# A change to a kernel

A Trainium2 kernel in raw Bass. Each change is traced through the code before it is run; then its result is given, and at the end why.

## The inputs

From the reference program:

~~~python
kernel_name = 'mk_adaln_d1_jaxref_r4_9f3fa3'
~~~

The reference program's inputs, by name, type and shape:

~~~text
L0_attn_x: float32 [1, 4096, 256]
L0_attn_mem: float32 [64, 256]
L0_attn_wq: float32 [256, 256]
L0_attn_wk: float32 [256, 256]
L0_attn_wv: float32 [256, 256]
L0_attn_wo: float32 [256, 256]
L0_attn_w1: float32 [1024, 256]
L0_attn_b1: float32 [1024]
L0_attn_w2: float32 [256, 1024]
L0_attn_b2: float32 [256]
L0_attn_lin1: float32 [256, 256]
L0_attn_lin2: float32 [256, 256]
L0_attn_alpha: float32 []
L0_attn_theta: float32 []
L0_ffn_wg: float32 [64, 256]
L0_ffn_shared_w1: float32 [1536, 256]
L0_ffn_shared_w2: float32 [256, 768]
L0_ffn_expert_w1: float32 [64, 1536, 256]
L0_ffn_expert_w2: float32 [64, 256, 768]
L0_c: float32 [1, 256]
L0_wmod: float32 [256, 1536]
~~~

## The kernel

This version passes the check below. Parts that the changes do not touch are left out, as marked.

~~~python
import math
from contextlib import ExitStack
import concourse.bass as bass
from concourse import mybir
F32 = mybir.dt.float32
F32R = mybir.dt.float32r
BF16 = mybir.dt.bfloat16
I32 = mybir.dt.int32
U32 = mybir.dt.uint32
ALU = mybir.AluOpType
ACT = mybir.ActivationFunctionType
AX = mybir.AxisListType.X
P = 128
D = 256
DC = D // P
HID = 1024
HC = HID // P
# ... lines 18 to 20 left out
TOKENS = 4096
TILES = TOKENS // P
CH = 512
TPC = CH // P
CHUNKS = TOKENS // CH
E = 64
TOPK = 8
HELD = 3
FFN = 768
FC = FFN // P
CAP = 160
CAP_B = CAP - P
HALF = CAP // 2
ROW = D + E + 1
# ... lines 35 to 39 left out
def wait_past(engine, sem, value):
    if isinstance(value, int) and value <= 0:
        return
    engine.wait_ge(sem, value)
def wait_apart(engine, sem, value, passed):
    engine.wait_ge(sem, value)
    engine.sem_inc(passed, 1)
# ... lines 47 to 66 left out
def inverse_sqrt(dve, done, calls, y, var, t):
# ... lines 68 to 76 left out
    for k, op in enumerate(ops):
        op().then_inc(done, 1)
        dve.wait_ge(done, calls * RSQRT_OPS + k + 1)
def shared_buffers(nc, ctx, inner):
    def sb(where, name, shape, dt=F32):
        return where.enter_context(nc.sbuf_tensor(name, shape, dt))
    return {
        "mod": sb(ctx, "mod", [P, 6, D]),
        "ident": sb(ctx, "ident", [P, P]),
        "early": sb(ctx, "early", [P, HC * CH]),
        "last_row": sb(ctx, "last_row", [P, TPC, ROW]),
        "last_index": sb(ctx, "last_index", [P, TPC, TOPK], U32),
        "w1T": [sb(inner, f"w1T_{part}", [P, DC, HID], F32R) for part in ("high", "low")],
        "w2T": [sb(inner, f"w2T_{part}", [P, HC, D], F32R) for part in ("high", "low")],
        "b1c": sb(inner, "b1c", [P, HC]),
        "b2c": sb(inner, "b2c", [P, DC]),
        "pair": [sb(inner, f"pair_{part}", [P, HC, P], F32R) for part in ("high", "low")],
# ... lines 94 to 96 left out
def cut(pair, *at):
    return tuple(t[at] for t in pair)
def memory_stage(nc, T, buf, psum, S):
    with ExitStack() as ctx:
        def sb(name, shape, dt=F32):
            return ctx.enter_context(nc.sbuf_tensor("a_" + name, shape, dt))
# ... lines 103 to 114 left out
        step = sb("step", [P, 1])
# ... lines 116 to 119 left out
        fill = sb("fill", [P, 2, ROW])
# ... lines 121 to 149 left out
        h = flat(buf["last_row"][:])[:, 0:HID]
        e_sum = flat(buf["last_row"][:])[:, HID:HID + D]
        gp = sb("gp", [P, HID])
        hT = buf["pair"]
# ... lines 154 to 174 left out
        LAST = TILES
        def tiles(eng, body):
            for n in range(4):
                body(n, n, n // 2)
            with eng.Fori(1, TILES // 4) as i:
                for q in range(4):
                    body(i * 4 + q, q, i * 2 + q // 2)
            body(LAST, 0, LAST // 2)
        slots = T["slots"].rearrange("(e r) d -> r e d", e=E)
        CLEARED = E // (TILES // 2)
        def known(n, least):
            return not isinstance(n, int) or n >= least
# ... lines 187 to 190 left out
        def _(sp):
# ... lines 192 to 218 left out
            def step(n, p):
                sp.wait_ge(S("xn"), n) if known(n, 1) else sp.wait_ge(S("xm"), 1)
                sp.dma_start(x_in[p][:], x_rows[bass.ds((n + 1) * P, P), :]).then_inc(S(f"x_in{p}"), 16)
                keep_xT(n)
                keep_swaT(n - 1)
# ... lines 224 to 231 left out
            def clear_slots(i):
                part = bass.ds(i * CLEARED, CLEARED)
                for half, rows in enumerate((P, CAP_B)):
                    sp.dma_start(slots[half * P:half * P + rows, part, :],
                                 fill[0:rows, half, :].unsqueeze(1).to_broadcast([rows, CLEARED, ROW]))\
                        .then_inc(S("slots_out"), 16)
            step(0, 0)
# ... lines 239 to 241 left out
            step(1, 1)
# ... lines 243 to 246 left out
            step(2, 0)
# ... lines 248 to 252 left out
            with sp.Fori(1, TILES // 2 - 1) as i:
                step(i * 2 + 1, 1)
                clear_slots(i)
                step(i * 2 + 2, 0)
# ... lines 257 to 270 left out
        def _(pool):
# ... lines 272 to 305 left out
            pool.tensor_copy(fill[:, :, D + E:ROW].bitcast(I32), slot_id[:].unsqueeze(2)).then_inc(S("fill"), 1)
# ... lines 307 to 310 left out
            def sums(m):
                pool.wait_ge(S("dz"), 2 * m + 2)
                if m is LAST:
# ... lines 314 to 316 left out
            def body(n, q, pairs):
                pool.wait_ge(S("xm_high"), n + 1)
                wait_past(pool, S("dW_mm"), 4 * n - 8)
                pool.tensor_tensor(xms[q][1][:], xm[:], xms[q][0][:].bitcast(F32), ALU.subtract)\
                    .then_inc(S("xm_low"), 1)
                if known(n, 2):
                    if not known(n, 3):
                        pool.wait_ge(S("d_zero"), 1)
                    sums(n - 2)
                pool.wait_ge(S("prec"), n + 1)
                pool.tensor_tensor(prob[:], prob[:], prec[:].unsqueeze(2).to_broadcast([P, HEADS, 2 * P]),
                                   ALU.mult).then_inc(S("prob"), 1)
                pool.wait_ge(S("sg"), n + 1)
                if known(n, 1):
                    wait_past(pool, S("hT_mm"), 2 * n)
                    wait_past(pool, S("h_low"), n)
                    pool.tensor_tensor(h[:], zb[:], sg[:], ALU.mult).then_inc(S("h"), 1)
                pool.wait_ge(S("om"), n + 1)
                pool.wait_ge(S("h"), n + 1)
                pool.tensor_tensor(om[:], h[:], om[:], ALU.mult).then_inc(S("h_om"), 1)
                pool.wait_ge(S("h_om"), n + 1)
                wait_past(pool, S("dz"), 2 * n)
                pool.tensor_tensor(gp[:], om[:], sg[:], ALU.add).then_inc(S("gp"), 1)
                if not known(n, 1):
                    weight_low(6, "w2n_low", dW2, w2n)
                pool.wait_ge(S("e"), n + 1)
                wait_past(pool, S("e_sum"), n)
                pool.tensor_tensor(e_sum[:], e_sum[:], e[:], ALU.add).then_inc(S("e_sum"), 1)
                if known(n, 1) and not known(n, 2):
                    pool.wait_ge(S("stats"), 4)
                    pool.memset(dz_sum[:], 0.0).then_inc(S("d_zero"), 1)
            tiles(pool, body)
# ... lines 349 to 351 left out
        def _(act):
# ... lines 353 to 357 left out
            def turned(n):
# ... lines 359 to 362 left out
                wait_past(act, S("z_mm"), 2 * n)
# ... lines 364 to 378 left out
            def dz_high(m, pm):
                if m is LAST:
# ... lines 381 to 386 left out
                elif not known(m, 2):
                    act.wait_ge(S("stats"), CHUNKS)
# ... lines 389 to 394 left out
            def body(n, q, pairs):
# ... lines 396 to 431 left out
                if n is not LAST:
# ... lines 433 to 441 left out
                for g in range(2):
                    act.wait_ge(S("hT_mm"), 2 * n + g + 1)
                    wait_past(act, S("pred_mm"), n)
                    act.copy(flat(hT[0][:, 4 * g:4 * g + 4, :]), bank(3 + g)).then_inc(S("hT_high"), 1)
                if n is not LAST:
# ... lines 447 to 471 left out
            tiles(act, body)
# ... lines 473 to 475 left out
            act.copy(flat(hT[0][:]), first_xT(buf)).then_inc(S("xT_first_high"), 1)
# ... lines 477 to 486 left out
        def _(dve):
# ... lines 488 to 523 left out
            def turned_low(n):
                dve.wait_ge(S("xT_high"), n + 1)
                wait_past(dve, S("z_mm"), 2 * n)
# ... lines 527 to 561 left out
            def body(n, q, pairs):
# ... lines 563 to 590 left out
                for g in range(2):
                    dve.wait_ge(S("z_mm"), 2 * n + g + 1)
# ... lines 593 to 615 left out
                if n is not LAST:
# ... lines 617 to 622 left out
                if first:
# ... lines 624 to 626 left out
                    dve.tensor_scalar(step[:], theta[:], -1.0, None, ALU.mult).then_inc(S("rates"), 1)
                for g in range(2):
# ... lines 629 to 632 left out
                    dve.tensor_tensor(flat(hT[1][:, 4 * g:4 * g + 4, :]), bank(3 + g),
                                      flat(hT[0][:, 4 * g:4 * g + 4, :]).bitcast(F32), ALU.subtract)\
# ... lines 635 to 638 left out
                if n is not LAST:
# ... lines 640 to 642 left out
                if first:
# ... lines 644 to 647 left out
                    dve.tensor_scalar(b2row[:], b2row[:], step[:, 0:1], None, ALU.mult).then_inc(S("b2row"), 1)
# ... lines 649 to 651 left out
                elif known(n, 3) and not known(n, 4):
                    deviations(1, range(1, CHUNKS))
# ... lines 654 to 657 left out
                dve.scalar_tensor_tensor(out=e[:], in0=bank(7, D), scalar=step[:, 0:1], in1=b2row[:],
# ... lines 659 to 672 left out
            tiles(dve, body)
            error_low(LAST, 0)
            dve.wait_ge(S("xT_first_high"), 1)
            dve.tensor_tensor(flat(hT[1][:]), first_xT(buf), flat(hT[0][:]).bitcast(F32), ALU.subtract)\
# ... lines 677 to 689 left out
            for b, at in ((b1c, slice(0, HC)), (b2c, slice(HC, HC + DC))):
                dve.scalar_tensor_tensor(out=b[:], in0=b[:], scalar=keep[:, 0:1], in1=psum[3][:, at],
# ... lines 692 to 695 left out
        def _(pe):
# ... lines 697 to 740 left out
            def gradient_w1(b, tiles, banks):
                pe.wait_ge(S("xm_low"), b - 1 + len(tiles))
                pe.wait_ge(S("dz_low"), 2 * (b - 1 + len(tiles)))
                for j in range(4):
                    yield j
                    for t, at in enumerate(tiles):
                        ins = mm_split(nc, bank(banks[j]),
                                       cut(xms[at], slice(None), slice((j // 2) * P, (j // 2 + 1) * P)),
                                       cut(dzs[t], slice(None), slice((j % 2) * CH, (j % 2 + 1) * CH)),
                                       t == 0, at == tiles[-1])
# ... lines 751 to 772 left out
            def hidden_layer(n, g, ks):
                for k in ks:
                    ins = mm_split(nc, bank(5 + g), cut(xTs, slice(None), k, slice(None)),
                                   cut(w1T, slice(None), k, slice(g * CH, (g + 1) * CH)), k == 0, k == DC - 1)
                if ks[-1] == DC - 1:
                    ins.then_inc(S("z_mm"), 1)
            def body(n, q, pairs):
# ... lines 780 to 838 left out
                if n is not LAST:
# ... lines 840 to 855 left out
                for k in range(HC):
# ... lines 857 to 860 left out
                    ins = mm_split(nc, bank(7, D), cut(hT, slice(None), k, slice(None)),
                                   cut(w2T, slice(None), k, slice(None)), k == 0, k == HC - 1)
# ... lines 863 to 870 left out
            tiles(pe, body)
            def last_w1(at, t, first, last):
                for j in range(4):
                    ins = mm_split(nc, bank(3 + j),
                                   cut(xms[at], slice(None), slice((j // 2) * P, (j // 2 + 1) * P)),
# ... lines 876 to 913 left out
            for j in range(HC):
                mm(psum[3][:, j:j + 1], dz_sum[:, j * P:(j + 1) * P], ones[:, 0:1], True, True)
            for j in range(DC):
                ins = mm(psum[3][:, HC + j:HC + j + 1], e_sum[:, j * P:(j + 1) * P], ones[:, 0:1], True, True)
            ins.then_inc(S("db_mm"), 1)
def token_stage(nc, T, buf, psum, S):
    with ExitStack() as ctx:
        def sb(name, shape, dt=F32):
            return ctx.enter_context(nc.sbuf_tensor("b_" + name, shape, dt))
# ... lines 923 to 928 left out
        s2T = split("s2T", [P, FC, D])
        before = sb("before", [P, P], BF16)
# ... lines 931 to 937 left out
        hidden = buf["early"][:].rearrange("p (j n) -> p j n", j=HC)
        h2 = split("h2", [P, HC, CH])
# ... lines 940 to 948 left out
        hm = sb("hm", [P, TPC, D])
        hT = sb("hT", [P, DC, CH])
        hTs = split("hT", [P, DC, CH])
# ... lines 952 to 956 left out
        top = sb("top", [P, TPC, TOPK])
        rest = sb("rest", [P, TPC, E])
        chosen = sb("chosen", [P, TPC, E])
        chosen_b = sb("chosen_b", [P, TPC, E], BF16)
        wsum = sb("wsum", [P, TPC])
        wrec = sb("wrec", [P, TPC])
        rank = sb("rank", [P, TPC, E])
# ... lines 964 to 971 stand in the diff
            return nc.tensor.matmul(out, lhsT, rhs, start=first, stop=last, skip_group_check=True)
        def wide(a, n):
            return a.unsqueeze(2).to_broadcast([P, TPC, n])
        def rows_of(a):
            return a.unsqueeze(1).to_broadcast([P, TPC, D])
        def block_of(a, k):
            return a[:, :, k * P:(k + 1) * P]
        def by_tile(a):
            return a.rearrange("p (t n) -> p t n", t=TPC)
        gT, sil, gTs = hidden, [hidden[:, FC + p, :] for p in range(2)], h2
# ... lines 982 to 988 stand in the diff
        s2_raw = hidden[:, 0:FC // 2, :].rearrange("p j n -> p (j n)")
        base = g2
        x_rows = T["x"].rearrange("(c t p) d -> p (c t) d", p=P, t=TPC)
        xT_tiles = T["xT"].rearrange("(c t p) d -> p (c t) d", p=P, t=TPC)
        swaT_tiles = T["swaT"].rearrange("(c t p) d -> p (c t) d", p=P, t=TPC)
        out_rows = T["out"][0:TOKENS, :].rearrange("(c t p) d -> p (c t) d", p=P, t=TPC)
        BANK_Z = range(8)
        BANK_FIRST = [3, 4, 5, 6] + W2T_AT
        BANK_SH = [2, 3, 4, 5, 6, 7, 0, 1, 2, 3, 4, 5]
        BANK_LAST = [3, 4, 2, 1, 7, 0, 5, 6, 3, 4, 2, 1]
        BANK_END = [2, 3, 4, 5, 0, 1, 6, 7, 2, 3, 4, 5]
        LAST = CHUNKS - 1
        LIST = 16 * TPC * TOPK
        block = ctx.enter_context(nc.Block())
        @block.sync
        def _(sp):
            def tiles(c):
                return bass.ds(c * TPC, TPC)
            def load_xT(c):
                wait_past(sp, S("xT_low"), c - 1)
                sp.dma_start(xT[:], xT_tiles[:, tiles(c), :]).then_inc(S("xT_in"), 16)
# ... lines 1010 to 1030 left out
            with sp.Fori(1, CHUNKS - 2) as c:
                load_xT(c + 2)
                load_swaT(c + 1)
                store(c)
                load(c + 1)
            load_swaT(CHUNKS - 1)
            store(CHUNKS - 2)
            load(CHUNKS - 1)
            store(CHUNKS - 1)
            sp.wait_ge(S("gT_low"), CHUNKS * FC)
            sp.dma_start(buf["early"][:, 0:DC * 2 * FFN], T["e1T"][0].rearrange("p k f -> p (k f)"))\
              .then_inc(S("w1_first"), 16)
            sp.wait_ge(S("row_out"), (CHUNKS - 1) * LIST)
            sp.wait_ge(S("level0"), 16 * TPC)
            sp.dma_start(first_rows(buf), slot_rows(T, 0)).then_inc(S("x_first"), 16)
            sp.wait_ge(S("base_out"), 16 * (CHUNKS - 1))
            sp.wait_ge(S("w1_first"), 16)
            sp.wait_ge(S("x_first"), 16)
        @block.gpsimd
        def _(pool):
            pool.memset(before[:], 1.0)
            pool.memset(every[:], 1.0)
            pool.memset(carry[:], 0.0).then_inc(S("set"), 1)
            pool.wait_ge(S("set"), 1)
            pool.affine_select(out=before[:], in_=before[:], compare_op=ALU.is_gt, fill=0.0, base=0,
                               pattern=[[1, P]], channel_multiplier=-1)
            pool.iota(slot_base[:], pattern=[[-CAP, E]], base=E * CAP, channel_multiplier=0,
# ... lines 1058 to 1081 stand in the diff
            for k in range(HELD):
                pool.wait_ge(S(f"level{k}"), 16 * TPC)
        @block.scalar
        def _(act):
            def turned_rows(c, banks):
                for g in range(2):
                    act.wait_ge(S("hT_mm"), 2 * c - 1 + g)
                    act.copy(hT[:, :, g * D:(g + 1) * D],
                             bank(banks[g]).rearrange("p (k t) -> p k t", k=DC)).then_inc(S("hT"), 1)
            def late(c):
                act.wait_ge(S("hT"), 2 * c)
                act.copy(flat(hTs[0][:]), flat(hT[:])).then_inc(S("hT_high"), 1)
# ... lines 1094 to 1100 stand in the diff
                act.copy(gTs[0][:, j, :], gT[:, j, :]).then_inc(S("gT_high"), 1)
            def silu(c, banks, j):
                act.wait_ge(S("sh_mm"), (c - 1) * 2 * FC + 2 * j + 1)
                wait_past(act, S("gT"), (c - 1) * FC + max(j - 1, 0))
                act.activation(sil[j % 2], bank(banks[2 * j]), ACT.Silu).then_inc(S("sil"), 1)
            def late_shared(c, banks):
                for j in range(FC):
                    silu(c, banks, j)
                    if j > 0:
                        gT_high(c, j - 1)
                gT_high(c, FC - 1)
            def x_high(c):
# ... lines 1113 to 1119 stand in the diff
                        wait_past(act, S("so_mm"), 2 * (c - 1))
                        act.activation(hidden[:, j, :], bank((BANK_Z if after else BANK_FIRST)[j]), ACT.Silu, bias=b1c[:, j:j + 1])\
                           .then_inc(S("h2"), 1)
                    if j > 0:
                        act.wait_ge(S("h2"), c * HC + j)
                        wait_past(act, S("om_mm"), 2 * c)
                        act.copy(h2[0][:, j - 1, :], hidden[:, j - 1, :]).then_inc(S("h2_high"), 1)
                if after:
                    turned_rows(c, (0, 1))
                    late(c)
                if not after:
                    act.wait_ge(S("s1_in"), 16 * len(s1_raw))
                    for cols, raw in s1_raw:
                        act.copy(s1_flat[0][:, cols], raw).then_inc(S("s1_high"), 1)
# ... lines 1134 to 1140 stand in the diff
                        wait_past(act, S("mT_mm"), 2 * c)
                        if g == 1:
                            wait_past(act, S("base_out"), (c - 1) * 16)
                        act.activation(block_of(dst, m), by_tile(bank(banks[m])), ACT.Sigmoid)\
                           .then_inc(S("gated"), 1)
                if after and more:
                    late_shared(c, BANK_SH)
            body(0, False, True)
# ... lines 1149 to 1158 stand in the diff
            gT_high(LAST, 1)
            for j in (2, 3, 4):
                silu(LAST, BANK_LAST, j)
            gT_high(LAST, 2)
            turned_rows(CHUNKS, (7, 0))
            gT_high(LAST, 3)
            silu(LAST, BANK_LAST, 5)
            gT_high(LAST, 4)
            late(CHUNKS)
            gT_high(LAST, 5)
            act.copy(buf["last_row"][:, :, 0:D], hm_last[:]).then_inc(S("row_x"), 1)
            late_shared(CHUNKS, BANK_END)
        @block.vector
        def _(dve):
            def clamps():
                dve.tensor_scalar(mod[:, 4, :], mod[:, 4, :], 1.0, None, ALU.add)
                clamp = hm
# ... lines 1176 to 1192 left out
            def h2_low(c):
                for g in range(4):
                    dve.wait_ge(S("h2_high"), c * HC + 2 * g + 2)
# ... lines 1196 to 1198 left out
            def scores(c, at):
                lp = bank(at, TPC * E).rearrange("p (t e) -> p t e", t=TPC)
                dve.wait_ge(S("gate_mm"), c)
                dve.tensor_reduce(lmax[:], lp, AX, ALU.max).then_inc(S("lmax"), 1)
                dve.wait_ge(S("lmax"), c)
                dve.tensor_tensor(lg[:], lp, wide(lmax[:], E), ALU.subtract).then_inc(S("lg"), 1)
            def hT_low(c):
                dve.wait_ge(S("hT_high"), c)
                low(flat(hTs[1][:]), flat(hT[:]), flat(hTs[0][:])).then_inc(S("hT_low"), 1)
            def route(c, row):
                dve.wait_ge(S("gate_exp"), c)
                dve.tensor_reduce(gsum[:], gate[:], AX, ALU.add).then_inc(S("gsum"), 1)
                dve.wait_ge(S("gsum"), c)
                dve.reciprocal(grec[:], gsum[:]).then_inc(S("grec"), 1)
                dve.wait_ge(S("grec"), c)
                dve.tensor_tensor(gate[:], gate[:], wide(grec[:], E), ALU.mult).then_inc(S("gate"), 1)
                wait_apart(dve, S("gate"), c, S("passed_dve"))
                for t in range(TPC):
                    ins = dve.max(top[:, t, :], gate[:, t, :])
                ins.then_inc(S("top"), 1)
                wait_apart(dve, S("top"), c, S("passed_dve"))
                for t in range(TPC):
                    dve.match_replace(out=rest[:, t, :], in_to_replace=top[:, t, :], in_values=gate[:, t, :],
                                      imm_value=-1.0)
                dve.tensor_reduce(wsum[:], top[:], AX, ALU.add).then_inc(S("rest"), 1)
                dve.wait_ge(S("rest"), c)
                dve.tensor_scalar(wsum[:], wsum[:], F32_EPS, None, ALU.max)
                dve.tensor_scalar(chosen_b[:], rest[:], 0.0, None, ALU.is_lt)
                dve.tensor_scalar(chosen[:], rest[:], 0.0, None, ALU.is_lt).then_inc(S("chosen"), 1)
                dve.wait_ge(S("chosen"), c)
# ... lines 1229 to 1235 stand in the diff
                for t in range(TPC):
                    wait_past(dve, S("carry"), (c - 1) * TPC + t)
                    dve.tensor_tensor(rank[:, t, :], psum[1][:, D + t * E:D + (t + 1) * E], carry[:], ALU.add)\
                       .then_inc(S("rank"), 1)
                    dve.wait_ge(S("rank"), (c - 1) * TPC + t + 1)
                    dve.tensor_tensor(carry[:], carry[:], psum[1][:, t * E:(t + 1) * E], ALU.add)\
                       .then_inc(S("carry"), 1)
                dve.scalar_tensor_tensor(out=fits[:], in0=rank[:], scalar=float(CAP), in1=chosen[:],
                                         op0=ALU.is_lt, op1=ALU.mult)
                dve.tensor_tensor(slot[:], slot_base[:].unsqueeze(1).to_broadcast([P, TPC, E]), rank[:], ALU.subtract)\
                   .then_inc(S("fits"), 1)
                dve.wait_ge(S("fits"), c)
                dve.tensor_tensor(slot[:], slot[:], fits[:], ALU.mult).then_inc(S("slot"), 1)
                wait_apart(dve, S("slot"), c, S("passed_dve"))
                for t in range(TPC):
                    ins = dve.max(slot8[:, t, :], slot[:, t, :])
# ... lines 1252 to 1258 stand in the diff
                dve.tensor_tensor(g1[:], g1[:], swaT[:], ALU.mult)
                dve.wait_ge(S("gated"), 4 * c + 4)
                dve.tensor_tensor(g2[:], g2[:], om[:], ALU.mult).then_inc(S("parts"), 1)
                dve.wait_ge(S("parts"), c + 1)
                dve.tensor_tensor(g1[:], g1[:], g2[:], ALU.add).then_inc(S("merged"), 1)
            def gT_low(c, j):
                dve.wait_ge(S("gT_high"), (c - 1) * FC + j + 1)
                low(gTs[1][:, j, :], gT[:, j, :], gTs[0][:, j, :]).then_inc(S("gT_low"), 1)
            def gated(c, banks, j):
                dve.wait_ge(S("sil"), (c - 1) * FC + j + 1)
                dve.wait_ge(S("sh_mm"), (c - 1) * 2 * FC + 2 * j + 2)
                wait_past(dve, S("so_mm"), (c - 1) * 2)
                dve.tensor_tensor(gT[:, j, :], bank(banks[2 * j + 1]), sil[j % 2], ALU.mult).then_inc(S("gT"), 1)
            def shared(c, banks):
                for j in range(FC):
# ... lines 1274 to 1276 left out
                gT_low(c, FC - 1)
            def base_rows(c, merges, x2, base=base):
                dve.wait_ge(S("merged"), merges)
                for g in range(2):
                    dve.wait_ge(S("so_mm"), 2 * c - 1 + g)
                    if not isinstance(c, int) or c < CHUNKS:
# ... lines 1283 to 1289 left out
            def residual(c, x2, hm, last):
# ... lines 1291 to 1312 left out
                    wait_past(dve, S("row_x"), c)
                for t in range(TPC):
                    ins = dve.tensor_scalar(hm[:, t, :], x2[:, t, :], moments[:, t, 0:1], rstd[:, t:t + 1],
                                            ALU.subtract, ALU.mult)
                ins.then_inc(S("hn"), 1)
                dve.wait_ge(S("hn"), c + 1)
# ... lines 1319 to 1330 stand in the diff
                        low(s1_flat[1][:, cols], raw, s1_flat[0][:, cols]).then_inc(S("s1_low"), 1)
                    x_low(c + 1)
                for m in range(DC):
                    dve.wait_ge(S("om_mm"), 2 * c + m + 1)
                    wait_past(dve, S("parts"), c)
# ... lines 1336 to 1342 stand in the diff
                if not after:
                    dve.wait_ge(S("s2_high"), 1)
                    low(flat(s2T[1][:]), s2_raw, flat(s2T[0][:])).then_inc(S("s2_low"), 1)
                if more:
                    if after:
                        x_low(c + 1)
                        base_rows(c, c + 1, x2)
                    residual(c, x2, hm, False)
                else:
                    for j in (0, 1):
                        gated(c, BANK_LAST, j)
                    residual(c, x2_last, hm_last, True)
            for g in range(4):
                low(flat(w2T[1][:, 2 * g:2 * g + 2, :]), bank(W2T_AT[g]), flat(w2T[0][:, 2 * g:2 * g + 2, :]))\
# ... lines 1357 to 1366 stand in the diff
            gT_low(LAST, 3)
            scores(CHUNKS, 5)
            gated(LAST, BANK_LAST, 5)
            gT_low(LAST, 4)
            hT_low(CHUNKS)
            gT_low(LAST, 5)
            route(CHUNKS, buf["last_row"])
            slots_of(CHUNKS, buf["last_index"])
            base_rows(CHUNKS - 1, CHUNKS, x2)
            shared(CHUNKS, BANK_END)
            base_rows(CHUNKS, CHUNKS, x2_last, last_base(buf))
        @block.tensor
        def _(pe):
            def turn(out, src):
                return nc.tensor.transpose(out, src, ident[:])
            def turn_rows(c, hm, banks=(0, 1)):
                pe.wait_ge(S("hm"), c)
                for g in range(2):
                    for b in range(4):
                        k, t = b // 2, 2 * g + b % 2
                        ins = turn(psum[banks[g]][:, b * P:(b + 1) * P], hm[:, t, k * P:(k + 1) * P])
                    ins.then_inc(S("hT_mm"), 1)
            def gates(c, at=2):
                pe.wait_ge(S("hT"), 2 * c)
                for t in range(TPC):
                    for k in range(DC):
                        ins = mm(psum[at][:, t * E:(t + 1) * E], hT[:, k, t * P:(t + 1) * P], wgT[:, k, :],
# ... lines 1394 to 1400 left out
            def shared_up(c, banks, step, blocks=range(2 * FC)):
                for i in blocks:
                    j, part = i // 2, i % 2
                    step(i)
                    if i >= 8:
                        pe.wait_ge(S("gT"), (c - 1) * FC + (i - 8) // 2 + 1)
                    col = (FC + j if part == 0 else j) * P
# ... lines 1408 to 1410 left out
                    ins.then_inc(S("sh_mm"), 1)
            def shared_down(c, order=((0, 0, range(FC)), (0, 1, range(FC)), (1, 0, range(FC)), (1, 1, range(FC)))):
                seen = -1
                for g, t, ks in order:
                    for k in ks:
                        if k > seen:
                            pe.wait_ge(S("gT_low"), (c - 1) * FC + max(k, 2) + 1)
                            seen = k
                        ins = mm_split(nc, psum[6 + g][:, t * D:(t + 1) * D],
                                       cut(gTs, slice(None), k, slice((2 * g + t) * P, (2 * g + t + 1) * P)),
                                       cut(s2T, slice(None), k, slice(None)), k == 0, k == FC - 1)
                    if t == 1:
                        ins.then_inc(S("so_mm"), 1)
# ... lines 1424 to 1455 left out
            def gate_of_attention(c, m):
                for k in range(DC):
                    ins = mm(bank(5 + m), linT[:, 0, k, m * P:(m + 1) * P], block_of(swaT, k), k == 0, k == DC - 1)
                ins.then_inc(S("lin_mm"), 1)
            def body(c, after, last=False):
                if after:
                    pe.wait_ge(S("xT_low"), c)
                for j in range(HC):
                    if not after and j >= 4:
# ... lines 1465 to 1467 left out
                    if j == 6 and after:
                        wait_past(pe, S("base_raw"), 2 * c - 2)
                    for k in range(DC):
                        ins = mm_split(nc, bank((BANK_Z if after else BANK_FIRST)[j]), cut(w1T, slice(None), k, slice(j * P, (j + 1) * P)),
                                       [block_of(a, k) for a in xTs], k == 0, k == DC - 1)
                    ins.then_inc(S("z_mm"), 1)
                if not after:
                    pe.wait_ge(S("lin_in"), 16)
                pe.wait_ge(S("swaT_in"), 16 * (c + 1))
                pe.wait_ge(S("h2"), c * HC + 6)
                gate_of_attention(c, 0)
                if after:
                    turn_rows(c, hm)
                pe.wait_ge(S("h2"), c * HC + 7)
                gate_of_attention(c, 1)
                if after:
                    gates(c)
                pe.wait_ge(S("h2"), c * HC + 5)
                for m in range(DC):
                    for k in range(HC):
                        if m == 0 and k % 2 == 0:
                            pe.wait_ge(S("h2_low"), c * 4 + k // 2 + 1)
                        ins = mm_split(nc, bank(3 + m), cut(w2T, slice(None), k, slice(m * P, (m + 1) * P)),
                                       cut(h2, slice(None), k, slice(None)), k == 0, k == HC - 1)
                    ins.then_inc(S("om_mm"), 1)
                if after:
                    ranks(c)
                for k in range(DC):
                    pe.wait_ge(S("om"), 2 * c + k + 1)
                    for m in range(DC):
                        ins = mm(bank((7, 0)[m]), linT[:, 1, k, m * P:(m + 1) * P], block_of(om, k), k == 0, k == DC - 1)
                        if k == DC - 1:
                            ins.then_inc(S("lin_mm"), 1)
                if after and not last:
# ... lines 1502 to 1511 left out
                if last:
                    shared_up(c, BANK_LAST, lambda i: after_merge(c, i), range(4, 2 * FC))
            body(0, False)
# ... lines 1515 to 1517 left out
            body(1, True)
            with pe.Fori(2, CHUNKS - 1) as c:
                body(c, True)
            body(LAST, True, last=True)
            pe.wait_ge(S("gT"), (LAST - 1) * FC + 3)
            turn_rows(CHUNKS, hm_last, (7, 0))
            pe.wait_ge(S("gT"), (LAST - 1) * FC + 4)
            gates(CHUNKS, 5)
            shared_down(LAST, ((0, 0, range(4)), (1, 0, range(4)), (0, 0, range(4, FC)), (1, 0, range(4, FC)),
                               (0, 1, range(FC)), (1, 1, range(FC))))
            shared_up(CHUNKS, BANK_END, lambda i: at_end(CHUNKS, i))
            shared_down(CHUNKS)
def first_rows(buf):
    return flat(buf["mod"][0:HALF, 0:3, :])[:, 0:2 * ROW].rearrange("p (h d) -> p h d", h=2)
# ... lines 1532 to 1535 left out
def scatter_rows(pool, T, row, index, ks, last_slot, done):
    for k in ks:
        for t in range(TPC):
            pool.indirect_dma_start(
                out=T["slots"], out_offset=bass.IndirectOffsetOnAxis(ap=index[:, t, k:k + 1], axis=0),
                in_=row[:, t, :], in_offset=None, bounds_check=last_slot, oob_is_err=False).then_inc(done(k), 16)
def expert_stage(nc, T, buf, psum, S):
    with ExitStack() as ctx:
        def sb(name, shape, dt=F32):
            return ctx.enter_context(nc.sbuf_tensor("c_" + name, shape, dt))
        mod, ident = buf["mod"], buf["ident"]
        w1 = [buf["early"][:, 0:DC * 2 * FFN].rearrange("p (k f) -> p k f", k=DC), sb("w1_1", [P, DC, 2 * FFN])]
        w2 = [sb(f"w2_{p}", [P, FC, D]) for p in range(2)]
        x = [first_rows(buf)] + [sb(f"x{q}", [HALF, 2, ROW])[:] for q in range(1, 4)]
        xT = [sb(f"xT{p}", [P, DC, CAP]) for p in range(2)]
        sil = sb("sil", [P, FC, CAP])
        gT = [sb(f"gT{p}", [P, FC, CAP]) for p in range(2)]
        yT = sb("yT", [P, DC, CAP])
        y = sb("y", [HALF, 2, D])
        H = FC // 2
# ... lines 1556 to 1558 left out
        def experts(eng, step, between=None):
            for n in range(4):
                step(n, n, 1, n // 2 + 1)
            if between:
                between()
            with eng.Fori(1, E // 4) as i:
                for q in range(4):
                    step(i * 4 + q, q, i + 1, i * 2 + q // 2 + 1)
        block = ctx.enter_context(nc.Block())
        @block.sync
        def _(sp):
# ... lines 1570 to 1573 left out
            def step(n, q, rows_in, weights_in):
                p = q % 2
                wait_past(sp, S("added"), (n - 3) * 32)
                if isinstance(n, int) and n >= HELD:
                    sp.wait_ge(S(f"level{n}"), 16 * TPC)
                if not isinstance(n, int) or n >= 1:
                    sp.dma_start(x[q], slot_rows(T, n)).then_inc(S(f"x_in{q}"), 16)
                    load_w2(n - 1, 1 - p)
                    wait_past(sp, S("h_mm"), (n - 1) * 4)
                    sp.dma_start(w1[p][:], T["e1T"][bass.ds(n, 1)].rearrange("a p k f -> p (a k) f"))\
                      .then_inc(S(f"w1_in{p}"), 16)
            def listed():
                for k in range(4, TOPK):
# ... lines 1587 to 1589 left out
            experts(sp, step, listed)
            load_w2(E - 1, 1)
        @block.scalar
        def _(act):
# ... lines 1594 to 1599 left out
            def step(n, q, rows_in, weights_in):
                p = q % 2
                act.wait_ge(S("xT_mm"), n + 1)
                wait_past(act, S("h_mm"), (n - 1) * 4)
                act.copy(flat(xT[p][:]), psum[0][:, 0:DC * CAP]).then_inc(S("xT"), 1)
                if not isinstance(n, int) or n >= 1:
                    y_cols(n - 1)
                for g in range(2):
                    act.wait_ge(S("h_mm"), 4 * n + 2 * g + 1)
                    wait_past(act, S("gT"), 2 * n - 1 + g)
                    act.activation(flat(sil[:, g * H:(g + 1) * H, :]), psum[1 + 2 * g][:, 0:H * CAP], ACT.Silu)\
                       .then_inc(S("sil"), 1)
            experts(act, step)
            y_cols(E - 1)
        @block.vector
        def _(dve):
# ... lines 1616 to 1623 left out
            def step(n, q, rows_in, weights_in):
                p = q % 2
                for g in range(2):
                    dve.wait_ge(S("sil"), 2 * n + g + 1)
                    dve.wait_ge(S("h_mm"), 4 * n + 2 * g + 2)
                    wait_past(dve, S("y_mm"), n - 1)
                    dve.tensor_tensor(flat(gT[p][:, g * H:(g + 1) * H, :]), psum[2 + 2 * g][:, 0:H * CAP],
                                      flat(sil[:, g * H:(g + 1) * H, :]), ALU.mult).then_inc(S("gT"), 1)
                if not isinstance(n, int) or n >= 1:
                    y_rows(n - 1, (q - 1) % 4)
            experts(dve, step)
            y_rows(E - 1, 3)
        @block.gpsimd
        def _(pool):
            last_row = pool.to_reg(TOKENS + CAP - 1)
            def step(n, q, rows_in, weights_in):
                wait_past(pool, S("added"), n * 32)
                wait_apart(pool, S("y"), n + 1, S("passed_pool"))
                for h in range(2):
                    token = x[q][:, h, D + E:ROW].bitcast(U32)
                    pool.indirect_dma_start(
                        out=T["out"], out_offset=bass.IndirectOffsetOnAxis(ap=token, axis=0),
                        in_=y[:, h, :], in_offset=None, bounds_check=last_row, oob_is_err=True,
                        compute_op=ALU.add).then_inc(S("added"), 16)
            last_slot = pool.to_reg(E * CAP - 1)
            scatter_rows(pool, T, buf["last_row"], buf["last_index"], range(HELD, TOPK), last_slot,
                         lambda k: S(f"level{k}"))
            pool.wait_ge(S("base_out"), 16)
            experts(pool, step)
            pool.wait_ge(S("added"), E * 32)
        @block.tensor
        def _(pe):
# ... lines 1656 to 1663 left out
            def up(n, p, weights_in):
                wait_past(pe, S(f"w1_in{p}"), (weights_in - (1 - p)) * 16)
                pe.wait_ge(S("xT"), n + 1)
                for g in range(2):
                    for part in range(2):
                        wait_past(pe, S("sil" if part == 0 else "gT"), 2 * n - 1 + g)
                        for j in range(H):
                            col = ((FC if part == 0 else 0) + g * H + j) * P
# ... lines 1672 to 1675 left out
            def down(n, p, weights_in):
                pe.wait_ge(S(f"w2_in{p}"), weights_in * 16)
                wait_past(pe, S("yT"), n)
                for g in range(2):
                    pe.wait_ge(S("gT"), 2 * n + g + 1)
                    for m in range(DC):
                        for k in range(g * H, (g + 1) * H):
                            ins = mm(psum[Y_BANK[m]][:, 0:CAP], w2[p][:, k, m * P:(m + 1) * P], gT[p][:, k, :],
                                     k == 0, k == FC - 1)
# ... lines 1685 to 1693 left out
            def step(n, q, rows_in, weights_in):
                p = q % 2
                late = not isinstance(n, int) or n >= 1
                turn_x(n, q, rows_in)
                if late:
                    down(n - 1, 1 - p, weights_in - (1 - p))
                up(n, p, weights_in)
                if late:
                    turn_y(n - 1)
            experts(pe, step)
# ... lines 1704 to 1717 left out
def kernel(**inputs):
# ... lines 1719 to 1727 left out
    arrays = {
# ... lines 1729 to 1738 left out
        "b1c": np.ascontiguousarray(w["attn_b1"].reshape(HC, P).T),
# ... lines 1740 to 1747 left out
        "e2T": np.ascontiguousarray(e2.reshape(E, D, FC, P).transpose(0, 3, 2, 1)),
# ... lines 1749 to 1752 left out
    T = {k: nc.dram_tensor("in_" + k, v.shape, mybir.dt.from_np(v.dtype), kind="ExternalInput").ap()
         for k, v in arrays.items()}
# ... lines 1755 to 1757 left out
    T["slots"] = nc.dram_tensor("slots", (E * CAP, ROW), F32, kind="Internal").ap()
# ... lines 1759 to 1761 left out
~~~

## The check

Each version is built for the chip and then run in the instruction-level simulator with its race detector on. The run must end, and the outputs must be finite and agree with the reference within bounds. A version can fail by a data race, a semaphore race, a deadlock, NaN or inf, wrong values, a read of memory that it has not written, or a refusal by the build. The simulator fills memory that was never written with NaN and refuses most reads of bytes that still belong to an earlier tile.

## Change 1, to the kernel above

~~~diff
--- before.py
+++ after.py
@@ -964,8 +964,8 @@
         fits = sb("fits", [P, TPC, E])
         slot = sb("slot", [P, TPC, E])
         slot8 = sb("slot8", [P, TPC, TOPK])
-        index = sb("index", [P, TPC, TOPK], U32)
-        row = sb("row", [P, TPC, ROW])
+        index = [sb(f"index{p}", [P, TPC, TOPK], U32) for p in range(2)]
+        row = [sb(f"row{p}", [P, TPC, ROW]) for p in range(2)]
         def bank(b, n=CH):
             return psum[b][:, 0:n]
         def mm(out, lhsT, rhs, first, last):
@@ -982,7 +982,7 @@
         x2_last, hm_last = xT, swaT
         s1_flat = [flat(t[:]) for t in s1T]
         s1_raw, at = [], 0
-        for t in (row, buf["last_row"], hT):
+        for t in (row[0], buf["last_row"], hT):
             n = min(math.prod(t.shape[1:]), DC * 2 * FFN - at)
             s1_raw.append((slice(at, at + n), flat(t[:])[:, 0:n]))
             at += n
@@ -1058,24 +1058,37 @@
                       allow_small_or_imprecise_dtypes=True)
             pool.iota(token[:], pattern=[[P, TPC]], base=0, channel_multiplier=1).then_inc(S("route_const"), 1)
             def tokens(c, row):
-                if not isinstance(c, int) or c > 1:
-                    wait_apart(pool, S("row_out"), (c - 1) * LIST, S("passed_pool"))
+                if not isinstance(c, int) or c > 2:
+                    wait_apart(pool, S("row_out"), (c - 2) * LIST, S("passed_pool"))
                 pool.tensor_copy(row[:, :, D + E:ROW].bitcast(I32), token[:].unsqueeze(2)).then_inc(S("row_id"), 1)
                 wait_apart(pool, S("row_id"), c, S("passed_pool"))
                 pool.tensor_scalar(token[:], token[:], float(CH), None, ALU.add).then_inc(S("token"), 1)
                 wait_apart(pool, S("token"), c, S("passed_pool"))
-            def scatter(c, row, index, ks, done):
+            def pace(c, k):
+                at = (None, ("sh_mm", (c - 1) * 2 * FC + 9), ("sh_mm", c * 2 * FC), ("so_mm", 2 * c),
+                      ("z_mm", (c + 1) * HC + 5), ("lin_mm", (c + 1) * 4 + 1), ("om_mm", (c + 1) * 2 + 1),
+                      ("om_mm", (c + 1) * 2 + 2))[k]
+                if at:
+                    wait_apart(pool, S(at[0]), at[1], S("passed_pool"))
+            def scatter(c, row, index, ks, done, step=None):
                 wait_apart(pool, S("weight"), c, S("passed_pool"))
                 wait_apart(pool, S("row_x"), c, S("passed_pool"))
                 wait_apart(pool, S("index"), c, S("passed_pool"))
-                scatter_rows(pool, T, row, index, ks, last_slot, done)
+                for k in ks:
+                    if step:
+                        step(c, k)
+                    scatter_rows(pool, T, row, index, (k,), last_slot, done)
             last_slot = pool.to_reg(E * CAP - 1)
             pool.wait_ge(S("s1_low"), len(s1_raw))
-            tokens(1, row)
-            scatter(1, row, index, range(TOPK), lambda k: S("row_out"))
-            with pool.Fori(2, CHUNKS) as c:
-                tokens(c, row)
-                scatter(c, row, index, range(TOPK), lambda k: S("row_out"))
+            def routed_chunk(c, p, step):
+                tokens(c, row[p])
+                scatter(c, row[p], index[p], range(TOPK), lambda k: S("row_out"), step)
+            routed_chunk(1, 1, pace)
+            routed_chunk(2, 0, pace)
+            with pool.Fori(3, LAST, 2) as c:
+                routed_chunk(c, 1, pace)
+                routed_chunk(c + 1, 0, pace)
+            routed_chunk(LAST, 1, None)
             tokens(CHUNKS, buf["last_row"])
             scatter(CHUNKS, buf["last_row"], buf["last_index"], range(HELD), lambda k: S(f"level{k}"))
             pool.wait_ge(S("row_out"), (CHUNKS - 1) * LIST)
@@ -1094,7 +1107,7 @@
                 act.wait_ge(S("lg"), c)
                 act.activation(gate[:], lg[:], ACT.Exp).then_inc(S("gate_exp"), 1)
             def copy_rows(c, hm, row):
-                wait_past(act, S("row_out"), (c - 1) * LIST)
+                wait_past(act, S("row_out"), (c - 2) * LIST)
                 act.copy(row[:, :, 0:D], hm[:]).then_inc(S("row_x"), 1)
             def gT_high(c, j):
                 act.wait_ge(S("gT"), (c - 1) * FC + j + 1)
@@ -1113,7 +1126,7 @@
                 act.wait_ge(S("xT_in"), 16 * c)
                 wait_past(act, S("z_mm"), c * HC)
                 act.copy(xTs[0][:], xT[:]).then_inc(S("xT_high"), 1)
-            def body(c, after, more):
+            def body(c, after, more, p=None):
                 for j in range(HC + 1):
                     if j < HC:
                         act.wait_ge(S("z_mm"), c * HC + j + 1)
@@ -1134,7 +1147,7 @@
                 if more:
                     x_high(c + 1)
                 if after:
-                    copy_rows(c, hm, row)
+                    copy_rows(c, hm, row[p])
                 for g, (dst, banks) in enumerate(((g1, (5, 6)), (g2, (7, 0)))):
                     for m in range(DC):
                         act.wait_ge(S("lin_mm"), c * 4 + 2 * g + m + 1)
@@ -1149,10 +1162,12 @@
             act.wait_ge(S("s2_in"), 16)
             act.copy(flat(s2T[0][:]), s2_raw).then_inc(S("s2_high"), 1)
             act.wait_ge(S("s2_low"), 1)
-            body(1, True, True)
-            with act.Fori(2, CHUNKS - 1) as c:
-                body(c, True, True)
-            body(LAST, True, False)
+            body(1, True, True, 1)
+            body(2, True, True, 0)
+            with act.Fori(3, LAST, 2) as c:
+                body(c, True, True, 1)
+                body(c + 1, True, True, 0)
+            body(LAST, True, False, 1)
             silu(LAST, BANK_LAST, 0)
             silu(LAST, BANK_LAST, 1)
             gT_high(LAST, 0)
@@ -1229,7 +1244,7 @@
                 dve.reciprocal(wrec[:], wsum[:]).then_inc(S("wrec"), 1)
                 dve.wait_ge(S("wrec"), c)
                 if row is not buf["last_row"]:
-                    wait_past(dve, S("row_out"), (c - 1) * LIST)
+                    wait_past(dve, S("row_out"), (c - 2) * LIST)
                 dve.tensor_tensor(row[:, :, D:D + E], gate[:], wide(wrec[:], E), ALU.mult).then_inc(S("weight"), 1)
             def slots_of(c, index):
                 dve.wait_ge(S("rank_mm"), c)
@@ -1252,7 +1267,7 @@
                 ins.then_inc(S("slot8"), 1)
                 dve.wait_ge(S("slot8"), c)
                 if index is not buf["last_index"]:
-                    wait_past(dve, S("row_out"), (c - 1) * LIST)
+                    wait_past(dve, S("row_out"), (c - 2) * LIST)
                 dve.tensor_scalar(index[:], slot8[:], -1.0, float(E * CAP), ALU.mult, ALU.add).then_inc(S("index"), 1)
             def merge(c):
                 dve.wait_ge(S("gated"), 4 * c + 2)
@@ -1319,12 +1334,12 @@
                 dve.tensor_tensor(hm[:], hm[:], rows_of(mod[:, 4, :]), ALU.mult).then_inc(S("hscaled"), 1)
                 dve.wait_ge(S("hscaled"), c + 1)
                 dve.tensor_tensor(hm[:], hm[:], rows_of(mod[:, 3, :]), ALU.add).then_inc(S("hm"), 1)
-            def body(c, after, more):
+            def body(c, after, more, p=None):
                 h2_low(c)
                 if after:
                     scores(c, 2)
                     hT_low(c)
-                    route(c, row)
+                    route(c, row[p])
                 else:
                     for i, (cols, raw) in enumerate(s1_raw):
                         dve.wait_ge(S("s1_high"), i + 1)
@@ -1336,7 +1351,7 @@
                     dve.tensor_scalar(block_of(om, m), by_tile(bank(3 + m)), b2c[:, m:m + 1], None, ALU.add)\
                        .then_inc(S("om"), 1)
                 if after:
-                    slots_of(c, index)
+                    slots_of(c, index[p])
                 if after and more:
                     shared(c, BANK_SH)
                 merge(c)
@@ -1357,10 +1372,12 @@
                     .then_inc(S("w2T_low"), 1)
             clamps()
             body(0, False, True)
-            body(1, True, True)
-            with dve.Fori(2, CHUNKS - 1) as c:
-                body(c, True, True)
-            body(LAST, True, False)
+            body(1, True, True, 1)
+            body(2, True, True, 0)
+            with dve.Fori(3, LAST, 2) as c:
+                body(c, True, True, 1)
+                body(c + 1, True, True, 0)
+            body(LAST, True, False, 1)
             for j in (2, 3, 4):
                 gated(LAST, BANK_LAST, j)
                 gT_low(LAST, j - 2)
~~~

### Trace

1. The diff, hunk by hunk.
   - `index` and `row` become lists of two SBUF tensors each.
   - `s1_raw` borrows `row[0]`.
   - Pool: `tokens` waits on `row_out` at `(c - 2) * LIST`, guarded by `c > 2`. `pace` adds waits on `sh_mm`, `so_mm`, `z_mm`, `lin_mm`, `om_mm`. `scatter` issues one k at a time. The chunks run as 1, 2, a `Fori(3, LAST, 2)` with two per trip, then LAST.
   - Act: `copy_rows` waits at `(c - 2) * LIST`. `body` takes `p`, and its loop is unrolled by two.
   - DVE: the weight write in `route` and the index write in `slots_of` wait at `(c - 2) * LIST`. Its loop is unrolled the same way.

2. Trip counts. TOKENS = 4096 and CH = 512 give CHUNKS = 8 and LAST = 7. `Fori(3, 7, 2)` gives c = 3 and 5, so the chunks are 1, 2, 3, 4, 5, 6, 7. Parities are 1→1, 2→0, 3→1, 4→0, 5→1, 6→0, 7→1 on Pool, Act and DVE alike. Chunk 8 uses `last_row` and `last_index`. PE keeps `Fori(2, CHUNKS - 1)`, which covers 2..6. The counts agree.

3. Are the new buffers filled before they are read? For each chunk, Act writes columns 0:D of `row[p]`, DVE writes D:D+E and Pool writes the token column. `scatter` waits for `weight`, `row_x` and `index` at c, and `row_id` is waited for inside `tokens`. All of ROW = 321 columns are written under the right name. Each `index[p]` is written whole by `slots_of(c, index[p])`. This closes.

4. `row[0]` as raw storage for s1. It is filled and consumed in body 0, and Pool waits for `s1_low` at `len(s1_raw)` before any token write. Chunk 1 writes `row[1]`. Chunk 2 writes `row[0]` on Act and DVE after their body 0 work. DVE performs the `s1_low` subtractions in body 0, and Act's chunk 2 copy follows `late(2)`, which needs `hT` values from the transposes of `hm` rows that DVE produces after them. The shape is unchanged, so the slices of `s1_raw` are too.

5. Space. Growth is 4 × 321 × 4 = 5136 bytes for a row and 4 × 8 × 4 = 128 for an index, 5264 bytes per partition. Many allocations are in omitted lines, so the total cannot be formed.

6. Can `pace` deadlock? For c = 1: k = 1 needs `sh_mm` ≥ 9, k = 2 needs 12, k = 3 needs `so_mm` ≥ 2, k = 4 needs `z_mm` ≥ 21, k = 5 needs `lin_mm` ≥ 9, k = 6 and 7 need `om_mm` ≥ 5 and 6. The last four fall in PE body 2. Does PE body 2 need chunk 1's scatter? `copy_rows(2)` and the writes in `route(2)` and `slots_of(2)` wait at value 0, which `wait_past` skips. It does not.

7. A middle trip, c = 4. k = 7 needs `om_mm` ≥ 12, the end of the om products in body 5. In body 5 DVE's `route(5, row[1])` waits for `row_out` ≥ 3 × 512 = 1536, which is chunks 1 to 3. Chunk 3's last list needs `om_mm` ≥ 10, reached in body 4. No cycle. Last paced trip, c = 6: `z_mm` ≥ 61 of 64, `lin_mm` ≥ 29, `om_mm` ≥ 16, all supplied by body 7. Body 7 waits for `row_out` ≥ 2560, chunks 1 to 5, whose pacing ends in body 6. Chunk 7 has no pace. No deadlock appears.

8. What does `row_out` ≥ `(c - 2) * LIST` prove? LIST = 16 × 4 × 8 = 512, the 32 scatters of one chunk at 16 each. The scatters of chunks 1 to 7 all increment the one semaphore: `lambda k: S("row_out")`. Before the change, Pool waited for `(c - 1) * LIST` before going on to chunk c. Everything issued had then landed, so each threshold had only one possible set of increments.

9. The new sequence. Pool issues chunk 1 from `row[1]`, then chunk 2 from `row[0]` with no `row_out` wait. At `tokens(3, row[1])` it waits for 512, but up to 64 scatters, worth 1024, have been issued. Can 512 arrive without all of chunk 1? The Trainium skill, on DMA, says that each of 16 engines posts its own +1, that completion across the engines is unordered, and that two DMAs in flight sharing one semaphore can fill each other's count. It asks for one semaphore per in-flight slot. Chunk 2's early completions can therefore stand in for a missing one of chunk 1.

10. Does the pacing close it? `pace(2, k)` waits only on PE products. Those PE values depend on Act and DVE work for `row[0]`, whose `row_out` wait at c = 2 is skipped. For c = 3, DVE's `route(3, row[1])` waits for 512 while Pool may be issuing chunk 2, which is the same ambiguity. The gap makes chunk 1 likely to have landed in time, but no semaphore edge says so. Being on the same Pool queue gives no completion order by the skill's account. Nothing printed closes this.

11. Consequence at c = 3. `copy_rows(3)`, the weight write, the index write and the token copy overwrite `row[1]` or `index[1]`, which chunk 1's scatters read. The guard of each is the ambiguous threshold, so a data race could stand behind it. The same holds for c = 4 to 7, with thresholds 1024 to 2560 while a later chunk is in flight.

12. Other waits in the code. The `added` wait in the expert stage on Pool is for everything issued, `n * 32`. The loads use `x_in{q}` and `w1_in{p}` per slot, and the last lists use `level{k}`. The end waits at `(CHUNKS - 1) * LIST` = 3584 are exact totals, so they stay sound.

13. Weighing. Parity, initialisation, pacing and end totals hold. The fault is the shared `row_out` with two chunks in flight: the wait at 512 can be met by different sets of increments. That stands first as a semaphore race, with the overwrite of `row[p]` behind it. The doubt left is whether the checker treats the Pool queue's completions as ordered, and the unseen space total.

Verdict before the run: it fails with a semaphore race (chance of passing: 30 in 100).

### Result

The version failed with a semaphore race.

~~~text
SemaphoreRace: Activation (I-4673) waits for semaphore $115 b_row_out >= 512, which can be met by Pool (I-3963) (incremented it to 16), Pool (I-3964) (incremented it to 32), Pool (I-3965) (incremented it to 48), Pool (I-3966) (incremented it to 64), Pool (I-3969) (incremented it to 80), Pool (I-3970) (incremented it to 96), Pool (I-3971) (incremented it to 112), Pool (I-3972) (incremented it to 128), Pool (I-3975) (incremented it to 144), Pool (I-3976) (incremented it to 160), Pool (I-3977) (incremented it to 176), Pool (I-3978) (incremented it to 192), Pool (I-3981) (incremented it to 208), Pool (I-3982) (incremented it to 224), Pool (I-3983) (incremented it to 240), Pool (I-3984) (incremented it to 256), Pool (I-3987) (incremented it to 272), Pool (I-3988) (incremented it to 288), Pool (I-3989) (incremented it to 304), Pool (I-3990) (incremented it to 320), Pool (I-3993) (incremented i
~~~

## Trying a fix

Steps 9 to 11 hold. Activation (I-4673) waiting for `b_row_out` >= 512 is `copy_rows` at c = 3; the Pool increments printed before the message is cut start chunk 1's. Each `row` and `index` slot needs its own semaphore, also in `tokens`, `route`, `slots_of` and the end waits.

~~~diff
--- before.py
+++ after.py
@@ -1041,5 +1041,6 @@
             sp.dma_start(buf["early"][:, 0:DC * 2 * FFN], T["e1T"][0].rearrange("p k f -> p (k f)"))\
               .then_inc(S("w1_first"), 16)
-            sp.wait_ge(S("row_out"), (CHUNKS - 1) * LIST)
+            for p in range(2):
+                sp.wait_ge(S(f"row_out{p}"), (CHUNKS // 2 - 1 + p) * LIST)
             sp.wait_ge(S("level0"), 16 * TPC)
             sp.dma_start(first_rows(buf), slot_rows(T, 0)).then_inc(S("x_first"), 16)
@@ -1058,7 +1059,7 @@
                       allow_small_or_imprecise_dtypes=True)
             pool.iota(token[:], pattern=[[P, TPC]], base=0, channel_multiplier=1).then_inc(S("route_const"), 1)
-            def tokens(c, row):
+            def tokens(c, row, p=0):
                 if not isinstance(c, int) or c > 2:
-                    wait_apart(pool, S("row_out"), (c - 2) * LIST, S("passed_pool"))
+                    wait_apart(pool, S(f"row_out{p}"), (c - 2 + p) * (LIST // 2), S("passed_pool"))
                 pool.tensor_copy(row[:, :, D + E:ROW].bitcast(I32), token[:].unsqueeze(2)).then_inc(S("row_id"), 1)
                 wait_apart(pool, S("row_id"), c, S("passed_pool"))
@@ -1082,6 +1083,6 @@
             pool.wait_ge(S("s1_low"), len(s1_raw))
             def routed_chunk(c, p, step):
-                tokens(c, row[p])
-                scatter(c, row[p], index[p], range(TOPK), lambda k: S("row_out"), step)
+                tokens(c, row[p], p)
+                scatter(c, row[p], index[p], range(TOPK), lambda k: S(f"row_out{p}"), step)
             routed_chunk(1, 1, pace)
             routed_chunk(2, 0, pace)
@@ -1092,5 +1093,6 @@
             tokens(CHUNKS, buf["last_row"])
             scatter(CHUNKS, buf["last_row"], buf["last_index"], range(HELD), lambda k: S(f"level{k}"))
-            pool.wait_ge(S("row_out"), (CHUNKS - 1) * LIST)
+            for p in range(2):
+                pool.wait_ge(S(f"row_out{p}"), (CHUNKS // 2 - 1 + p) * LIST)
             for k in range(HELD):
                 pool.wait_ge(S(f"level{k}"), 16 * TPC)
@@ -1107,6 +1109,6 @@
                 act.wait_ge(S("lg"), c)
                 act.activation(gate[:], lg[:], ACT.Exp).then_inc(S("gate_exp"), 1)
-            def copy_rows(c, hm, row):
-                wait_past(act, S("row_out"), (c - 2) * LIST)
+            def copy_rows(c, hm, row, p):
+                wait_past(act, S(f"row_out{p}"), (c - 2 + p) * (LIST // 2))
                 act.copy(row[:, :, 0:D], hm[:]).then_inc(S("row_x"), 1)
             def gT_high(c, j):
@@ -1148,5 +1150,5 @@
                     x_high(c + 1)
                 if after:
-                    copy_rows(c, hm, row[p])
+                    copy_rows(c, hm, row[p], p)
                 for g, (dst, banks) in enumerate(((g1, (5, 6)), (g2, (7, 0)))):
                     for m in range(DC):
@@ -1221,5 +1223,5 @@
                 dve.wait_ge(S("hT_high"), c)
                 low(flat(hTs[1][:]), flat(hT[:]), flat(hTs[0][:])).then_inc(S("hT_low"), 1)
-            def route(c, row):
+            def route(c, row, p=0):
                 dve.wait_ge(S("gate_exp"), c)
                 dve.tensor_reduce(gsum[:], gate[:], AX, ALU.add).then_inc(S("gsum"), 1)
@@ -1245,7 +1247,7 @@
                 dve.wait_ge(S("wrec"), c)
                 if row is not buf["last_row"]:
-                    wait_past(dve, S("row_out"), (c - 2) * LIST)
+                    wait_past(dve, S(f"row_out{p}"), (c - 2 + p) * (LIST // 2))
                 dve.tensor_tensor(row[:, :, D:D + E], gate[:], wide(wrec[:], E), ALU.mult).then_inc(S("weight"), 1)
-            def slots_of(c, index):
+            def slots_of(c, index, p=0):
                 dve.wait_ge(S("rank_mm"), c)
                 for t in range(TPC):
@@ -1268,5 +1270,5 @@
                 dve.wait_ge(S("slot8"), c)
                 if index is not buf["last_index"]:
-                    wait_past(dve, S("row_out"), (c - 2) * LIST)
+                    wait_past(dve, S(f"row_out{p}"), (c - 2 + p) * (LIST // 2))
                 dve.tensor_scalar(index[:], slot8[:], -1.0, float(E * CAP), ALU.mult, ALU.add).then_inc(S("index"), 1)
             def merge(c):
@@ -1340,5 +1342,5 @@
                     scores(c, 2)
                     hT_low(c)
-                    route(c, row[p])
+                    route(c, row[p], p)
                 else:
                     for i, (cols, raw) in enumerate(s1_raw):
@@ -1352,5 +1354,5 @@
                        .then_inc(S("om"), 1)
                 if after:
-                    slots_of(c, index[p])
+                    slots_of(c, index[p], p)
                 if after and more:
                     shared(c, BANK_SH)
~~~

Before chunk c, slot p has received exactly `(c - 2 + p) * (LIST // 2)`: 512, 1024, 1536 at c = 3, 5, 7 and 512, 1024 at c = 4, 6. Pool waits for that count before issuing more on the slot, so later increments are ordered after the counted ones. The end totals are 1536 and 2048. One semaphore is added. Left-out uses of `row_out`, the way `S` makes names and the unseen space total remain risks, but a pass is likely. Chance of passing: 82 in 100.

The patched version passed the check.

The run confirms the split of `row_out` by slot, and the patched version was not run on a chip. The patch cures the fault and keeps both buffers, the pacing and the overlap of two chunks. It leaves one order that the buffers do not need: `tokens(CHUNKS, buf["last_row"])` takes the default `p=0` and waits for 1536 on `row_out0`, though those scatters do not read `last_row`.

## Why change 1 failed

Among equal DMA increments, as on `row_out` here, one that a wait does not count is safe only if it is ordered after the wait or after the increments counted. The Trainium skill on DMA gives the reason to separate slots: transfers in flight on one semaphore can fill each other's count.

Before the change, Pool's own wait for all earlier chunks put each new chunk's increments after the counted ones, which also protected the waits of Activation and DVE.

A chip could be harmed: SWDGE engines finish independently, so `row[1]` could be overwritten while a lagging engine still reads it. Not run.

The trace in hindsight. Steps 9, 10 and 11 decided it, and they hold. The result settles the first of the two doubts of step 13: the checker does not accept issue order on the Pool queue as completion order here. Step 5 left the space total open on left-out lines; the patched version keeps both buffers and passes, so space was no obstacle. It also keeps `pace`, which bears out steps 6 and 7: the pacing brings no deadlock.

To carry over. When a DMA source buffer is doubled and the reuse wait is relaxed by one round, check whether both rounds in flight increment the same semaphore; if so, an intermediate threshold does not show that the older round is done, unless the newer round's increments are ordered after that wait or after the increments it counts. Waits on other engines' progress between the issues repair that only where they give one of these two orders.
